# A change to a kernel

A Trainium2 kernel in raw Bass. Each change is traced through the code before it is run; then its result is given, and at the end why.

## The inputs

From the reference program:

~~~python
kernel_name = 'mk_audio_tower_d1_tok_audfeat768_r4_106b0e'
~~~

The reference program's inputs, by name, type and shape:

~~~text
x: float32 [16, 750, 192]
L0_attn_Wq: float32 [192, 192]
L0_attn_bq: float32 [192]
L0_attn_Wk: float32 [192, 192]
L0_attn_bk: float32 [192]
L0_attn_Wv: float32 [192, 192]
L0_attn_bv: float32 [192]
L0_attn_Wp: float32 [192, 192]
L0_attn_bp: float32 [192]
L0_ffn_weights_in: float32 [21, 192]
L0_ffn_weights_out: float32 [21, 192]
~~~

## The kernel

This version passes the check below. Parts that the changes do not touch are left out, as marked.

~~~python
import concourse.bass as bass
from concourse import mybir
from contextlib import ExitStack
def audio_tower_kernel(nc, x, Wq, bq, Wk, bk, Wv, bv, Wp, bp, W_in, W_out, out):
    F32, F32R = mybir.dt.float32, mybir.dt.float32r
    ALU = mybir.AluOpType
    ACT = mybir.ActivationFunctionType
    AX = mybir.AxisListType
    NBATCH, ROWS, D = x.shape
    SEGMENT, DILATION = 128, 2
    SEGTOK = SEGMENT // DILATION
    NTOK = -(-ROWS // SEGMENT) * SEGTOK
    P = 128
    NT = NTOK // P
    LAST = (ROWS - (NT - 1) * P * DILATION + DILATION - 1) // DILATION
    HD = 16
    HEADS = D // HD
    CH = D // 2
    GH = CH // HD
    NODES = W_in.shape[0]
    XD = D + NODES
    LEAVES = 32
    PAIRS = NBATCH // 2
    BANK = 512
    PAD = 256
    SCALE = float(D) ** -0.5
    EPS = 1e-5
    TREE_STEPS = 11
    A0 = 128
    B0 = D - A0
    CONSTANTS = 11
    STEPS_AT_END = 5.0
    ctx = ExitStack()
    with ctx:
        def sb(name, shape, dt=F32):
            return ctx.enter_context(nc.sbuf_tensor(name, shape, dt))
        def sem(name):
            return ctx.enter_context(nc.semaphore(name))
        ident = sb("ident", [P, P])
        head_mask = sb("head_mask", [CH, CH])
        w_nat = sb("w_nat", [CH, 3, 2, 2 * A0])
        w_hi = sb("w_hi", [P, 2, 3 * D], F32R)
        w_lo = sb("w_lo", [P, 2, 3 * D], F32R)
        wp_nat = sb("wp_nat", [CH, 2, D])
        wp_ext = sb("wp_ext", [CH, 2, XD])
        w_in = sb("w_in", [NODES, D])
        w_in_sum = sb("w_in_sum", [NODES, 1])
# ... lines 48 to 56 left out
        bp_col = sb("bp_col", [CH, 2])
        bp_row = sb("bp_row", [1, XD])
        head_share = sb("head_share", [1, CH])
        bv_diag = sb("bv_diag", [CH, 2, CH])
        m_const = sb("m_const", [CH, 2, XD])
        w_out_raw = sb("w_out_raw", [P, D])
        w_out_round = sb("w_out_round", [P, D], F32R)
        w_out_split = sb("w_out_split", [P, D], F32R)
        minus_half = sb("minus_half", [P, NT])
        x_tok = [sb(f"x_tok{i}", [P, NT, XD + 1]) for i in range(2)]
        x_ch = sb("x_ch", [CH, 2, NT, P + NODES])
        s_max = sb("s_max", [P, NT])
        seg_p = sb("seg_p", [P, NT, SEGTOK])
        seg_pt = sb("seg_pt", [P, NT, P])
        seg_rz = sb("seg_rz", [P, NT])
        h_ext = [sb(f"h_ext{i}", [P, NT, XD]) for i in range(2)]
        stats1 = sb("stats1", [P, NT, 6])
        moments1 = sb("moments1", [P, NT, 2])
# ... lines 75 to 92 left out
        kv = sb("kv", [CH, 2, CH])
        mix = sb("mix", [CH, 2, XD])
        h2_ext = sb("h2_ext", [P, 2, NT, XD])
        stats2 = sb("stats2", [P, NT, 6])
        moments2 = sb("moments2", [P, NT, 2])
# ... lines 98 to 101 left out
        reach = sb("reach", [P, 2 * NT, NODES])
        tail1 = sb("tail1", [P, 2 * NT])
        tail2 = sb("tail2", [P, 2 * NT])
        coef = sb("coef", [P, 2 * NT, LEAVES])
        coef_split = sb("coef_split", [P, 2 * NT, 4 * LEAVES])
        coef_t = sb("coef_t", [P, 2, NT * P], F32R)
        kept = sb("kept", [P, NT, D])
        result = sb("result", [P, 2 * NT, D])
        psum = ctx.enter_context(nc.psum_tensor("psum", [P, 8 * BANK], F32))
        def bank(b, n=1):
            return psum[:, b * BANK:(b + n) * BANK]
        def tiles_in(b, width):
            return bank(b, 2).rearrange("p (t c) -> p t c", c=PAD)[:, 0:NT, 0:width]
        yt_ps = [bank(b) for b in (5, 0)]
        x_ch_ps = [bank(6 + c) for c in range(2)]
        k_ps = [bank(3 + c) for c in range(2)]
        qv_ps = bank(5, 3).rearrange("p (t c) -> p t c", c=BANK)
        SW = P + NODES
        s_ps = bank(0)[:, 0:NT * SW].rearrange("p (t c) -> p t c", c=SW)
        coef_ps = [bank(b) for b in (6, 7)]
        k_tok_ps = bank(3, 2).rearrange("p (g x) -> p g x", x=BANK)[:, :, 0:NT * CH].rearrange("p g (t c) -> p t g c", c=CH)
        seg_pt_ps = bank(0)[0:SEGTOK, 0:NT * P].rearrange("p (t c) -> p t c", c=P)
        kv_ps = bank(5)[0:CH, 0:2 * CH].rearrange("p (g c) -> p g c", c=CH)
        ffn_ps = bank(5, 3).rearrange("p (t c) -> p t c", c=PAD)[:, :, 0:D]
        h_ps = tiles_in(1, XD + 1)
        q_ch_ps = [bank(3 + c) for c in range(2)]
        mix_ps = bank(5)[0:CH, 0:2 * XD].rearrange("p (g c) -> p g c", c=XD)
        out_ps = tiles_in(1, XD)
        w_ps = bank(3, 3).rearrange("p (m c) -> p m c", c=BANK)[:, :, 0:2 * D].rearrange("p m (a o) -> p a m o", a=2)
        wp_ps = bank(2)[0:CH, 0:2 * D].rearrange("p (g c) -> p g c", g=2)
        router_ps = bank(0)[0:CH, 0:2 * NODES].rearrange("p (g n) -> p g n", g=2)
        wp_router_ps = bank(1)[0:CH, 0:2 * NODES].rearrange("p (g n) -> p g n", g=2)
        bp_router_ps = bank(1)[0:1, 2 * NODES:3 * NODES]
        m_const_ps = bank(3)[0:CH, 0:2 * XD].rearrange("p (g c) -> p g c", g=2)
        ident_built, const_built, tiles_cleared = sem("ident_built"), sem("const_built"), sem("tiles_cleared")
        w_in_loaded, w_loaded, wp_loaded = sem("w_in_loaded"), sem("w_loaded"), sem("wp_loaded")
        biases_loaded, w_out_loaded = sem("biases_loaded"), sem("w_out_loaded")
        w_transposed, wp_transposed, router_transposed = sem("w_transposed"), sem("wp_transposed"), sem("router_transposed")
        w_in_centred, router_ready, w_high_done = sem("w_in_centred"), sem("router_ready"), sem("w_high_done")
        wp_router_done, setup_dve = sem("wp_router_done"), sem("setup_dve")
        wp_ready, m_const_done, const_ready = sem("wp_ready"), sem("m_const_done"), sem("const_ready")
        x_loaded = [sem("x_loaded0"), sem("x_loaded1")]
        x_ch_done, x_ch_copied = sem("x_ch_done"), sem("x_ch_copied")
        s_done, s_max_done, x_router_copied, s_shifted = sem("s_done"), sem("s_max_done"), sem("x_router_copied"), sem("s_shifted")
        seg_exp_done, seg_pt_done, seg_pt_copied = sem("seg_exp_done"), sem("seg_pt_done"), sem("seg_pt_copied")
        h_done, seg_rz_done, h_copied = sem("h_done"), sem("seg_rz_done"), sem("h_copied")
        stats1_done, moments1_done, var1_done, rstd1_done = sem("stats1_done"), sem("moments1_done"), sem("var1_done"), sem("rstd1_done")
        y_done, y_twice_done = sem("y_done"), sem("y_twice_done")
        yt_done, yt_high_done = sem("yt_done"), sem("yt_high_done")
        yt_low_done = sem("yt_low_done")
        k_done, k_max_done, k_neg_done, k_shift_done = sem("k_done"), sem("k_max_done"), sem("k_neg_done"), sem("k_shift_done")
        k_exp_done, k_tok_done, k_tok_copied, k_rsum_done = sem("k_exp_done"), sem("k_tok_done"), sem("k_tok_copied"), sem("k_rsum_done")
        qv_done, v_copied = sem("qv_done"), sem("v_copied")
        q_max_done, q_shifted, q_exp_done, q_sum_done, q_rsum_done, q_norm0_done, q_norm1_done = (
            sem("q_max_done"), sem("q_shifted"), sem("q_exp_done"), sem("q_sum_done"), sem("q_rsum_done"), sem("q_norm0_done"), sem("q_norm1_done"))
        q_ch_done, q_ch_copied = sem("q_ch_done"), sem("q_ch_copied")
        kv_done, kv_masked, mix_done, mix_ready = sem("kv_done"), sem("kv_masked"), sem("mix_done"), sem("mix_ready")
        out_done, h2_done = sem("out_done"), sem("h2_done")
        stats2_done, moments2_done, var2_done, rstd2_done, logits_done = (
            sem("stats2_done"), sem("moments2_done"), sem("var2_done"), sem("rstd2_done"), sem("logits_done"))
        gelu_done, coef_high_done, coef_done = sem("gelu_done"), sem("coef_high_done"), sem("coef_done")
        tree_step = sem("tree_step")
        coef_t_done, coef_t_copied, ffn_done, result_done = sem("coef_t_done"), sem("coef_t_copied"), sem("ffn_done"), sem("result_done")
        wait_passed = sem("wait_passed")
        tokens_kept = sem("tokens_kept")
        stored = sem("stored")
        def wait(eng, semaphore, count):
            if not (isinstance(count, int) and count <= 0):
                eng.wait_ge(semaphore, count)
        def wait_first(eng, semaphore, count):
            eng.wait_ge(semaphore, count)
            eng.nop().then_inc(wait_passed, 1)
        def schedule(eng, slot, looped=PAIRS - 1):
            slot(None, None, (0, 0), None)
            slot(None, (0, 0), (0, 1), None)
            slot((0, 0), (0, 1), (1, 0), None)
            slot((0, 1), (1, 0), (1, 1), None)
            slot((1, 0), (1, 1), (2, 0), 0)
            slot((1, 1), (2, 0), (2, 1), 0)
            with eng.Fori(2, looped) as j:
                slot((j, 0), (j, 1), (j + 1, 0), j - 1)
                slot((j, 1), (j + 1, 0), (j + 1, 1), j - 1)
            for j in range(looped, PAIRS - 1):
                slot((j, 0), (j, 1), (j + 1, 0), j - 1)
                slot((j, 1), (j + 1, 0), (j + 1, 1), j - 1)
            last = PAIRS - 1
            slot((last, 0), (last, 1), None, last - 1)
            slot((last, 1), None, None, last - 1)
            slot(None, None, None, last)
        def stages(b, pair):
            tree = pair if b is None or b[1] == 0 else None
            products = pair if b is None or b[1] == 1 else None
            return tree, products
        def number(batch):
            return 2 * batch[0] + batch[1]
        def ended_before(b, pair):
            if b is None:
                return None if pair is None else (PAIRS - 1, 1)
            if b[1] == 1:
                return b[0], 0
            return None if isinstance(b[0], int) and b[0] == 0 else (b[0] - 1, 1)
        def seg_half(s):
            return slice(s * SEGTOK, (s + 1) * SEGTOK)
        def is_ahead(batch):
            return batch[1] == 1
        def next_ahead(m):
            return None if m is None or m[1] == 1 else (m[0], 1)
        def normalise_queries(vec, g):
            h = slice(g * CH, (g + 1) * CH)
            return vec.tensor_tensor(q_norm[:, :, h].rearrange("p t (h c) -> p t h c", c=HD),
                                     q_exp[:, :, h].rearrange("p t (h c) -> p t h c", c=HD),
                                     q_rsum[:, :, g * GH:(g + 1) * GH].unsqueeze(3).to_broadcast([P, NT, GH, HD]), ALU.mult)
# ... lines 214 to 218 left out
        def _(sp):
            def load_x(batch):
                j, p = batch
                rows = x[bass.ds(number(batch), 1), :, :].rearrange("a r c -> (a r) c")
                whole = rows[0:(NT - 1) * P * DILATION, :].rearrange("(t q s) c -> q t s c", q=P, s=DILATION)
                sp.dma_start(x_tok[p][:, 0:NT - 1, 0:D], whole[:, :, 0, :]).then_inc(x_loaded[p], 16)
                rest = rows[(NT - 1) * P * DILATION:ROWS, :].rearrange("(q s) c -> q s c", s=DILATION)
                sp.dma_start(x_tok[p][0:LAST, NT - 1, 0:D], rest[:, 0, :]).then_inc(x_loaded[p], 16)
            sp.dma_start(w_in[:, :], W_in).then_inc(w_in_loaded, 16)
            sp.wait_ge(tiles_cleared, 2)
            load_x((0, 0))
            sp.dma_start(wp_nat[:, :, :], Wp.rearrange("(h o) i -> o h i", h=2)).then_inc(wp_loaded, 16)
            for col, b in ((bp_col, bp), (bv_col, bv), (bk_col, bk)):
                sp.dma_start(col[:, :], b.rearrange("(g c) -> c g", g=2),
                             allow_slow_non_contiguous=True).then_inc(biases_loaded, 16)
            sp.dma_start(bp_row[0:1, 0:D], bp.rearrange("(a c) -> a c", a=1)).then_inc(biases_loaded, 16)
            load_x((0, 1))
            sp.wait_ge(tiles_cleared, 4)
            for part in (0, 32):
                sp.dma_start(bq_raw[part:part + 1, :], bq.rearrange("(a c) -> a c", a=1)).then_inc(biases_loaded, 16)
            first = NODES // 2
            for s in range(4):
                at = s * LEAVES
                sp.dma_start(w_out_raw[at:at + NODES - 1, :], W_out[1:NODES, :]).then_inc(w_out_loaded, 16)
                sp.dma_start(w_out_raw[at + NODES - 1:at + NODES - 1 + NODES - first, :],
                             W_out[NODES - 1:NODES, :].to_broadcast([NODES - first, D])).then_inc(w_out_loaded, 16)
            def store(pair):
                sp.wait_ge(result_done, 2 * (pair + 1))
                dst = out[bass.ds(2 * pair, 2), :, :].rearrange("a (t q) c -> q (a t) c", q=P)
                sp.dma_start(dst, result[:, :, :]).then_inc(stored, 16)
            def slot(b, n, m, pair):
                if n is not None and not (isinstance(n[0], int) and n[0] + 1 >= PAIRS):
                    sp.wait_ge(h_done, number(n) + 1)
                    load_x((n[0] + 1, n[1]))
                if stages(b, pair)[1] is not None:
                    store(pair)
            schedule(sp, slot, looped=PAIRS - 2)
            sp.wait_ge(stored, 16 * PAIRS)
        @block.gpsimd
        def _(pool):
            for i in range(2):
                nc.gpsimd.memset(x_tok[i][:, NT - 1, 0:D], 0.0).then_inc(tiles_cleared, 1)
            nc.gpsimd.memset(ident[:, :], 0.0).then_inc(const_built, 1)
            nc.gpsimd.memset(head_mask[:, :], float(HD) ** -0.5).then_inc(const_built, 1)
            pool.wait_ge(const_built, 2)
            nc.gpsimd.affine_select(out=ident[:, :], in_=ident[:, :], compare_op=ALU.not_equal, fill=1.0,
                                    base=0, pattern=[[-1, P]], channel_multiplier=1).then_inc(ident_built, 1)
# ... lines 266 to 268 left out
            nc.gpsimd.affine_select(out=heads, in_=heads, compare_op=ALU.is_ge, fill=0.0, base=0,
                                    pattern=[[-HD, GH], [0, HD]], channel_multiplier=1).then_inc(const_built, 1)
            pool.wait_ge(const_built, 3)
            nc.gpsimd.affine_select(out=heads, in_=heads, compare_op=ALU.is_ge, fill=0.0, base=HD - 1,
                                    pattern=[[HD, GH], [0, HD]], channel_multiplier=-1).then_inc(const_built, 1)
            nc.gpsimd.memset(seg_pt[:, :, :], 0.0).then_inc(const_built, 1)
            for i in range(2):
                nc.gpsimd.memset(x_tok[i][:, :, XD:XD + 1], 1.0).then_inc(const_built, 1)
            nc.gpsimd.memset(ones_r[:, :].bitcast(F32), 1.0).then_inc(const_built, 1)
            nc.gpsimd.memset(head_share[:, :], 1.0 / HEADS).then_inc(const_built, 1)
            nc.gpsimd.memset(minus_half[:, :], -0.5).then_inc(const_built, 1)
            nc.gpsimd.memset(coef[:, :, :], 0.0).then_inc(const_built, 1)
            pool.wait_ge(const_built, CONSTANTS)
            HALF = NODES // 2
            flat_logits = logits[:, :, :, :].rearrange("p b t n -> p (b t) n")
            def step(pair, k, instruction):
                instruction.then_inc(tree_step, 1)
                wait_first(pool, tree_step, TREE_STEPS * pair + k if isinstance(pair, int) else pair * TREE_STEPS + k)
            def twice(a):
                return a.unsqueeze(3).to_broadcast([P, 2 * NT, a.shape[2], 2])
            child = reach[:, :, 1:NODES].rearrange("p t (n c) -> p t n c", c=2)
            def tree_paths(pair):
                wait_first(pool, logits_done, 2 * pair + 2)
                nc.gpsimd.tensor_scalar(child[:, :, :, 1], flat_logits[:, :, 0:HALF], 0.0, None, ALU.is_gt)
                step(pair, 1, nc.gpsimd.tensor_scalar(child[:, :, :, 0], flat_logits[:, :, 0:HALF], 0.0, None, ALU.is_le))
                for k, (lo, hi) in enumerate(((3, 7), (7, 15), (15, NODES))):
                    kids = reach[:, :, lo:hi].rearrange("p t (n c) -> p t n c", c=2)
                    step(pair, 2 + k, nc.gpsimd.tensor_tensor(kids, kids, twice(reach[:, :, (lo - 1) // 2:(hi - 1) // 2]), ALU.mult))
                step(pair, 5, nc.gpsimd.tensor_tensor(tail1[:, :], reach[:, :, HALF], reach[:, :, 5], ALU.add))
                step(pair, 6, nc.gpsimd.tensor_tensor(tail2[:, :], tail1[:, :], reach[:, :, 6], ALU.add))
            def tree_coefficients(pair):
                pool.wait_ge(gelu_done, pair + 1)
                wait(pool, coef_done, pair)
                head = coef[:, :, 0:NODES - 1].rearrange("p t (n c) -> p t n c", c=2)
                step(pair, 7, nc.gpsimd.tensor_tensor(head, child, twice(gelu[:, :, 0:HALF]), ALU.mult))
                step(pair, 8, nc.gpsimd.tensor_tensor(reach[:, :, NODES - 1], reach[:, :, NODES - 1], tail2[:, :], ALU.add))
                step(pair, 9, nc.gpsimd.tensor_tensor(coef[:, :, NODES - 1:NODES - 1 + NODES - HALF], reach[:, :, HALF:NODES],
                                                      gelu[:, :, HALF:NODES], ALU.mult))
                step(pair, 10, nc.gpsimd.tensor_scalar(tail1[:, :], gelu[:, :, NODES - 1], STEPS_AT_END, None, ALU.mult))
                step(pair, 11, nc.gpsimd.tensor_tensor(coef[:, :, LEAVES - 2], coef[:, :, LEAVES - 2], tail1[:, :], ALU.add))
            def second_moments(b):
                wait_first(pool, moments2_done, NT * (number(b) + 1))
                nc.gpsimd.tensor_scalar(var2[:, :], moments2[:, :, 1], EPS, None, ALU.add).then_inc(var2_done, 1)
                pool.wait_ge(var2_done, number(b) + 1)
                nc.gpsimd.tensor_tensor(rstd2[:, :], var2[:, :], minus_half[:, :], ALU.pow).then_inc(rstd2_done, 1)
                pool.wait_ge(rstd2_done, number(b) + 1)
                wait(pool, gelu_done, b[0])
                nc.gpsimd.tensor_tensor(logits[:, b[1], :, :], h2_ext[:, b[1], :, D:XD],
                                        rstd2[:, :].unsqueeze(2).to_broadcast([P, NT, NODES]),
                                        ALU.mult).then_inc(logits_done, 1)
            def slot(b, n, m, pair):
                tree, _ = stages(b, pair)
                if tree is not None:
                    wait_first(pool, h2_done, 2 * (2 * tree + 1))
                    if not (isinstance(tree, int) and tree == 0):
                        wait_first(pool, result_done, 2 * tree)
                    nc.gpsimd.tensor_copy(kept[:, :, :], h2_ext[:, 0, :, 0:D]).then_inc(tokens_kept, 1)
# ... lines 326 to 335 left out
                if b is not None:
                    pool.wait_ge(q_rsum_done, number(b) + 1)
                    wait(pool, q_ch_done, 2 * number(b))
                    normalise_queries(nc.gpsimd, 1).then_inc(q_norm1_done, 1)
                if n is not None:
                    wait_first(pool, y_done, NT * (number(n) + 1))
                    nc.gpsimd.tensor_copy(y[:, :, D:2 * A0], y[:, :, A0:D]).then_inc(y_twice_done, 1)
                if tree is not None:
                    tree_coefficients(tree)
            schedule(pool, slot)
        @block.scalar
        def _(act):
            for i, w in enumerate((Wq, Wv, Wk)):
                rows = w.rearrange("(h o) i -> o h i", h=2)
                act.dma_start(w_nat[:, i, :, 0:D], rows).then_inc(w_loaded, 16)
                act.dma_start(w_nat[:, i, :, D:2 * A0], rows[:, :, A0:D]).then_inc(w_loaded, 16)
            def copy_tokens(batch):
                for c in range(2):
                    act.wait_ge(x_ch_done, 2 * number(batch) + c + 1)
                    nc.scalar.activation(x_ch[:, c, :, 0:P],
                                         x_ch_ps[c][0:CH, 0:NT * P].rearrange("p (t c) -> p t c", c=P),
                                         ACT.Copy).then_inc(x_ch_copied, 1)
            def coefficients_high(pair):
                act.wait_ge(tree_step, TREE_STEPS * (pair + 1))
                nc.scalar.activation(coef4[:, :, :, 0, :], coef_twice, ACT.Copy).then_inc(coef_high_done, 1)
            def slot(b, n, m, pair):
                tree, products = stages(b, pair)
                if b is not None:
                    for c in range(2):
                        act.wait_ge(yt_done, 2 * number(b) + c + 1)
                        nc.scalar.activation(yt[:, c, :], yt_ps[c][:, 0:NT * P], ACT.Copy).then_inc(yt_high_done, 1)
                if m is not None and not is_ahead(m):
                    copy_tokens(m)
                if n is None and m is not None:
                    act.wait_ge(w_transposed, 1)
                    for a in range(2):
                        nc.scalar.activation(w_hi[:, a, :].rearrange("p (m o) -> p m o", m=3), w_ps[:, a],
                                             ACT.Copy).then_inc(w_high_done, 1)
                if n is not None:
                    act.wait_ge(seg_rz_done, number(n) + 1)
                    for t in range(NT):
                        nc.scalar.activation(h_ext[n[1]][:, t, :], h_ps[:, t, 0:XD], ACT.Copy,
                                             scale=seg_rz[:, t:t + 1]).then_inc(h_copied, 1)
                if products is not None and b is not None:
                    coefficients_high(pair)
                if b is not None:
                    act.wait_ge(k_shift_done, number(b) + 1)
                    for g in range(2):
                        nc.scalar.activation(k_exp[:, g, :], k_ps[g][0:CH, 0:NT * P], ACT.Exp,
                                             bias=k_shift[:, g:g + 1],
                                             accum_out=k_sum[:, g:g + 1]).then_inc(k_exp_done, 1)
                if b is not None:
                    act.wait_ge(q_shifted, NT * number(b) + NT - 1)
                    nc.scalar.activation(v_tok[:, 0:NT - 1, :], qv_ps[:, 0:NT - 1, D:2 * D], ACT.Copy).then_inc(v_copied, 1)
                    act.wait_ge(k_tok_done, number(b) + 1)
                    nc.scalar.activation(k_tok[:, :, :].rearrange("p t (g c) -> p t g c", c=CH), k_tok_ps,
                                         ACT.Copy).then_inc(k_tok_copied, 1)
                    act.wait_ge(q_shifted, NT * (number(b) + 1))
                    nc.scalar.activation(v_tok[:, NT - 1, :], qv_ps[:, NT - 1, D:2 * D], ACT.Copy).then_inc(v_copied, 1)
                    nc.scalar.activation(q_exp[:, :, :], q_exp[:, :, :], ACT.Exp).then_inc(q_exp_done, 1)
                if tree is not None:
                    act.wait_ge(logits_done, 2 * pair + 2)
                    nc.scalar.activation(gelu[:, :, :], logits[:, :, :, :].rearrange("p b t n -> p (b t) n"),
                                         ACT.Gelu).then_inc(gelu_done, 1)
                if products is not None and b is None:
                    coefficients_high(pair)
                if b is not None:
                    for g in range(2):
                        act.wait_ge(q_ch_done, 2 * number(b) + g + 1)
                        nc.scalar.activation(q_ch[:, g, :], q_ch_ps[g][0:CH, 0:NT * P], ACT.Copy).then_inc(q_ch_copied, 1)
                if products is not None:
                    for i in range(2):
                        act.wait_ge(coef_t_done, 2 * pair + i + 1)
                        nc.scalar.activation(coef_t[:, i, :], coef_ps[i][:, 0:NT * P], ACT.Copy).then_inc(coef_t_copied, 1)
                if m is not None:
                    act.wait_ge(s_shifted, 2 * (number(m) + 1))
                    nc.scalar.activation(seg_p[:, :, :], seg_p[:, :, :], ACT.Exp, scale=SCALE).then_inc(seg_exp_done, 1)
                if next_ahead(m) is not None:
                    copy_tokens(next_ahead(m))
                if m is not None:
                    if n is None:
                        act.wait_ge(const_built, CONSTANTS)
                    act.wait_ge(seg_pt_done, number(m) + 1)
                    for s in range(2):
                        h = seg_half(s)
                        nc.scalar.activation(seg_pt[h, :, h], seg_pt_ps[:, :, h], ACT.Copy).then_inc(seg_pt_copied, 1)
            schedule(act, slot)
        @block.vector
        def _(dve):
            steps = [0]
            def step(instruction):
                steps[0] += 1
                instruction.then_inc(setup_dve, 1)
                dve.wait_ge(setup_dve, steps[0])
            dve.wait_ge(w_in_loaded, 16)
            step(nc.vector.tensor_reduce(w_in_sum[:, :], w_in[:, :], AX.X, ALU.add))
            step(nc.vector.tensor_scalar(w_in_mean[:, :], w_in_sum[:, :], 1.0 / D, None, ALU.mult))
            nc.vector.tensor_scalar(w_in_c[:, :], w_in[:, :], w_in_mean[:, 0:1], None, ALU.subtract).then_inc(w_in_centred, 1)
            dve.wait_ge(router_transposed, 1)
            nc.vector.tensor_copy(x_ch[:, :, :, P:P + NODES],
                                  router_ps.unsqueeze(2).to_broadcast([CH, 2, NT, NODES])).then_inc(router_ready, 1)
            nc.vector.tensor_copy(router[:, :, :], router_ps).then_inc(router_ready, 1)
            def split_weights():
                for a in range(2):
                    dve.wait_ge(w_high_done, 2)
                    step(nc.vector.tensor_tensor(w_lo[:, a, :].rearrange("p (m o) -> p m o", m=3), w_ps[:, a],
                                                 w_hi[:, a, :].bitcast(F32).rearrange("p (m o) -> p m o", m=3), ALU.subtract))
            def extend_projection():
                dve.wait_ge(wp_transposed, 1)
                step(nc.vector.tensor_copy(wp_ext[:, :, 0:D], wp_ps))
                dve.wait_ge(wp_router_done, 1)
                step(nc.vector.tensor_copy(wp_ext[:, :, D:XD], wp_router_ps))
                dve.wait_ge(biases_loaded, 16 * 6)
                step(nc.vector.tensor_copy(bp_row[0:1, D:XD], bp_router_ps))
                for g in range(2):
                    step(nc.vector.tensor_scalar(bv_diag[:, g, :], head_mask[:, :], bv_col[:, g:g + 1], None, ALU.mult))
                nc.vector.nop().then_inc(wp_ready, 1)
            def finish_constants():
                step(nc.vector.tensor_copy(bq_round[:, :], bq_raw[:, :]))
                step(nc.vector.tensor_copy(bq_split[0:32, :], bq_round[0:32, :].bitcast(F32)))
                step(nc.vector.tensor_tensor(bq_split[32:64, :], bq_raw[32:64, :], bq_round[32:64, :].bitcast(F32), ALU.subtract))
                dve.wait_ge(m_const_done, 1)
                step(nc.vector.tensor_copy(m_const[:, :, :], m_const_ps))
                nc.vector.nop().then_inc(const_ready, 1)
                dve.wait_ge(w_out_loaded, 16 * 8)
                step(nc.vector.tensor_copy(w_out_round[:, :], w_out_raw[:, :]))
                step(nc.vector.tensor_copy(w_out_split[0:64, :], w_out_round[0:64, :].bitcast(F32)))
                step(nc.vector.tensor_tensor(w_out_split[64:P, :], w_out_raw[64:P, :], w_out_round[64:P, :].bitcast(F32), ALU.subtract))
                nc.vector.nop().then_inc(const_ready, 1)
            def by_head(a):
                return a.rearrange("p t (h c) -> p t h c", c=HD)
            def moments(source, stats, stats_done, result_, result_done_, count):
                for t in range(NT):
                    nc.vector.bn_stats(stats[:, t, :], source[:, t, 0:D]).then_inc(stats_done, 1)
                wait_first(dve, stats_done, NT * count)
                for t in range(NT):
                    nc.vector.bn_aggr(result_[:, t, :], stats[:, t, :]).then_inc(result_done_, 1)
            def slot(b, n, m, pair):
                nb = None if b is None else number(b)
                nn = None if n is None else number(n)
                _, products = stages(b, pair)
                nm = None if m is None else number(m)
                def add_residual(first, end):
                    dve.wait_ge(out_done, NT * nb + end)
                    nc.vector.tensor_tensor(h2_ext[:, b[1], first:end, :], out_ps[:, first:end, :], h_ext[b[1]][:, first:end, :],
                                            ALU.add).then_inc(h2_done, 1)
                def normalise():
                    dve.wait_ge(rstd1_done, nn + 1)
                    wait(dve, yt_done, 2 * nn)
                    for t in range(NT):
                        nc.vector.tensor_scalar(y[:, t, 0:D], h_ext[n[1]][:, t, 0:D], moments1[:, t, 0:1], rstd1[:, t:t + 1],
                                                ALU.subtract, ALU.mult).then_inc(y_done, 1)
                def shift_queries(t):
                    dve.wait_ge(qv_done, NT * nb + t + 1)
                    q_ps = qv_ps[:, t, 0:D].rearrange("p (h c) -> p h c", c=HD)
                    nc.vector.tensor_reduce(q_max[:, t, :], q_ps, AX.X, ALU.max).then_inc(q_max_done, 1)
                    dve.wait_ge(q_max_done, NT * nb + t + 1)
                    nc.vector.tensor_tensor(q_exp[:, t, :].rearrange("p (h c) -> p h c", c=HD), q_ps,
                                            q_max[:, t, :].unsqueeze(2).to_broadcast([P, HEADS, HD]),
                                            ALU.subtract).then_inc(q_shifted, 1)
                if b is not None:
                    dve.wait_ge(yt_high_done, 2 * nb + 1)
                    nc.vector.tensor_tensor(yt[:, 2, :], yt_ps[0][:, 0:NT * P], yt[:, 0, :].bitcast(F32),
                                            ALU.subtract).then_inc(yt_low_done, 1)
                    dve.wait_ge(yt_high_done, 2 * nb + 2)
                    low = yt[B0:P, 1, :]
                    nc.vector.tensor_tensor(low, yt_ps[1][B0:P, 0:NT * P], low.bitcast(F32), ALU.subtract).then_inc(yt_low_done, 1)
                if n is not None:
                    dve.wait_ge(h_done, nn + 1)
                    nc.vector.reciprocal(seg_rz[:, :], h_ps[:, :, XD]).then_inc(seg_rz_done, 1)
                ended = ended_before(b, pair)
                if ended is not None:
                    dve.wait_ge(h2_done, 2 * (number(ended) + 1))
                    moments(h2_ext[:, ended[1]], stats2, stats2_done, moments2, moments2_done, number(ended) + 1)
                if b is not None:
                    for g in range(2):
                        dve.wait_ge(k_done, 2 * nb + g + 1)
                        nc.vector.tensor_reduce(k_max[:, g:g + 1], k_ps[g][0:CH, 0:NT * P], AX.X, ALU.max).then_inc(k_max_done, 1)
                    dve.wait_ge(k_max_done, 2 * (nb + 1))
                    nc.vector.scalar_tensor_tensor(k_neg[:, :], k_max[:, :], -1.0, bk_col[:, :],
                                                   ALU.mult, ALU.subtract).then_inc(k_neg_done, 1)
                    dve.wait_ge(k_neg_done, nb + 1)
                    nc.vector.tensor_tensor(k_shift[:, :], k_neg[:, :], bk_col[:, :], ALU.add).then_inc(k_shift_done, 1)
                    wait(dve, q_norm0_done, nb)
                    wait(dve, q_norm1_done, nb)
                    for t in range(NT):
                        shift_queries(t)
                if n is not None:
                    dve.wait_ge(h_copied, NT * (nn + 1))
                    moments(h_ext[n[1]], stats1, stats1_done, moments1, moments1_done, nn + 1)
                if b is not None:
                    dve.wait_ge(q_exp_done, nb + 1)
                    nc.vector.tensor_reduce(q_sum[:, :, :], by_head(q_exp[:, :, :]), AX.X, ALU.add).then_inc(q_sum_done, 1)
                    dve.wait_ge(kv_done, nb + 1)
                    nc.vector.tensor_tensor(kv[:, :, :], kv_ps, head_mask[:, :].unsqueeze(1).to_broadcast([CH, 2, CH]),
                                            ALU.mult).then_inc(kv_masked, 1)
                    dve.wait_ge(q_sum_done, nb + 1)
                    nc.vector.reciprocal(q_rsum[:, :, :], q_sum[:, :, :]).then_inc(q_rsum_done, 1)
                    dve.wait_ge(q_rsum_done, nb + 1)
                    wait(dve, q_ch_done, 2 * nb)
                    normalise_queries(nc.vector, 0).then_inc(q_norm0_done, 1)
                    nc.vector.reciprocal(k_rsum[:, :], k_sum[:, :]).then_inc(k_rsum_done, 1)
                if products is not None:
                    dve.wait_ge(coef_high_done, pair + 1)
                    nc.vector.tensor_tensor(coef4[:, :, :, 1, :], coef_twice, coef4_f[:, :, :, 0, :],
                                            ALU.subtract).then_inc(coef_done, 1)
                if n is not None and products is None:
                    normalise()
                if b is not None:
                    dve.wait_ge(mix_done, nb + 1)
                    dve.wait_ge(k_rsum_done, nb + 1)
                    for g in range(2):
                        nc.vector.scalar_tensor_tensor(mix[:, g, :], mix_ps[:, g, :], k_rsum[:, g:g + 1], m_const[:, g, :],
                                                       ALU.mult, ALU.add).then_inc(mix_ready, 1)
                if m is not None:
                    dve.wait_ge(s_done, NT * (nm + 1))
                    for s in range(2):
                        h = seg_half(s)
                        nc.vector.tensor_reduce(s_max[h, :], s_ps[h, :, h], AX.X, ALU.max).then_inc(s_max_done, 1)
                    nc.vector.tensor_copy(x_tok[m[1]][:, :, D:XD], s_ps[:, :, P:P + NODES]).then_inc(x_router_copied, 1)
                    dve.wait_ge(s_max_done, 2 * (nm + 1))
                    for s in range(2):
                        h = seg_half(s)
                        nc.vector.tensor_tensor(seg_p[h, :, :], s_ps[h, :, h],
                                                s_max[h, :].unsqueeze(2).to_broadcast([SEGTOK, NT, SEGTOK]),
                                                ALU.subtract).then_inc(s_shifted, 1)
                if n is not None and products is not None:
                    normalise()
                if products is not None:
                    dve.wait_ge(ffn_done, pair + 1)
                    dve.wait_ge(tokens_kept, pair + 1)
                    wait(dve, stored, pair * 16)
                    nc.vector.tensor_tensor(result[:, 0:NT, :], ffn_ps[:, 0:NT], kept[:, :, :], ALU.add).then_inc(result_done, 1)
                    nc.vector.tensor_tensor(result[:, NT:2 * NT, :], ffn_ps[:, NT:2 * NT], h2_ext[:, 1, :, 0:D],
                                            ALU.add).then_inc(result_done, 1)
                if n is None and m is not None:
                    split_weights()
                    dve.wait_ge(const_built, CONSTANTS)
                if b is not None:
                    wait(dve, logits_done, nb - 1)
                    if b[1] == 0:
                        wait(dve, tokens_kept, b[0])
                    else:
                        wait(dve, result_done, 2 * b[0])
                    add_residual(0, NT - 1)
                if b is not None:
                    add_residual(NT - 1, NT)
                if n is None and m is not None:
                    extend_projection()
                if b is None and n is not None:
                    finish_constants()
            schedule(dve, slot)
        @block.tensor
        def _(pe):
            pe.wait_ge(ident_built, 1)
            pe.wait_ge(w_in_centred, 1)
            for g in range(2):
                last = nc.tensor.transpose(router_ps[:, g, :], w_in_c[:, g * CH:(g + 1) * CH], ident[0:NODES, 0:NODES])
            last.then_inc(router_transposed, 1)
            def transpose_weights():
                pe.wait_ge(w_loaded, 16 * 6)
                for i in range(3):
                    for a in range(2):
                        for h in range(2):
                            last_ = nc.tensor.transpose(w_ps[:, a, i, h * CH:(h + 1) * CH],
                                                        w_nat[:, i, h, a * A0:(a + 1) * A0], ident[0:CH, 0:CH])
                last_.then_inc(w_transposed, 1)
            def project_router():
                pe.wait_ge(wp_loaded, 16)
                for e in range(2):
                    for h in range(2):
# ... lines 607 to 618 left out
            def mix_biases():
                pe.wait_ge(wp_ready, 1)
                for g in range(2):
                    nc.tensor.matmul(m_const_ps[:, g, :], bv_diag[:, g, :], wp_ext[:, g, :], start=True, stop=False)
                    last_ = nc.tensor.matmul(m_const_ps[:, g, :], head_share[0:1, :], bp_row[0:1, :], start=False, stop=True)
                last_.then_inc(m_const_done, 1)
            HIGH_A, B_CHUNK, LOW_A = range(3)
            passes = [(HIGH_A, w_hi, 0), (HIGH_A, w_lo, 0), (LOW_A, w_hi, 0), (B_CHUNK, w_hi, 1), (B_CHUNK, w_lo, 1)]
            def transposes(out_, tiles, width):
                for t, tile in enumerate(tiles):
                    last_ = nc.tensor.transpose(out_[0:width, t * P:(t + 1) * P], tile, ident[:, :])
                return last_
            def slot(b, n, m, pair):
# ... lines 632 to 635 left out
                def keys(g):
                    for i, (c, w, a) in enumerate(passes):
                        if g == 0 and i == 0:
                            pe.wait_ge(yt_high_done, 2 * nb + 1)
                        if g == 0 and c == LOW_A:
                            pe.wait_ge(yt_low_done, 2 * nb + 1)
                        if g == 0 and c == B_CHUNK:
                            pe.wait_ge(yt_low_done, 2 * nb + 2)
                        at = 2 * D + g * CH
                        last_ = nc.tensor.matmul(k_ps[g][0:CH, 0:NT * P], w[:, a, at:at + CH], yt[:, c, :],
                                                 start=(i == 0), stop=(i == len(passes) - 1))
                    last_.then_inc(k_done, 1)
                def queries_and_values(t):
                    for i, (c, w, a) in enumerate(passes):
                        last_ = nc.tensor.matmul(qv_ps[:, t, 0:2 * D], yt[:, c, t * P:(t + 1) * P], w[:, a, 0:2 * D],
                                                 start=(i == 0), stop=(i == len(passes) - 1))
                        if i == 0:
                            nc.tensor.matmul(qv_ps[:, t, 0:D], ones_r[:, :], bq_split[:, :],
                                             start=False, stop=False, skip_group_check=True)
                    last_.then_inc(qv_done, 1)
                def token_transposes(batch):
                    pe.wait_ge(x_loaded[batch[1]], 32 * (batch[0] + 1))
                    for c in range(2):
                        transposes(x_ch_ps[c], [x_tok[batch[1]][:, t, c * CH:(c + 1) * CH] for t in range(NT)],
                                   CH).then_inc(x_ch_done, 1)
                def scores(t):
                    for c in range(2):
                        last_ = nc.tensor.matmul(s_ps[:, t, :], x_ch[:, c, t, 0:P], x_ch[:, c, t, :],
                                                 start=(c == 0), stop=(c == 1))
                    last_.then_inc(s_done, 1)
                def mixed(t):
                    for g in range(2):
                        last_ = nc.tensor.matmul(out_ps[:, t, :], q_ch[:, g, t * P:(t + 1) * P], mix[:, g, :],
                                                 start=(g == 0), stop=(g == 1))
                    last_.then_inc(out_done, 1)
                if b is not None:
                    pe.wait_ge(y_twice_done, nb + 1)
                    if isinstance(b[0], int) and nb == 0:
                        pe.wait_ge(const_ready, 1)
                    if b[1] == 0:
                        wait(pe, result_done, 2 * (b[0] - 1))
                    transposes(yt_ps[0], [y[:, t, 0:A0] for t in range(NT)], P).then_inc(yt_done, 1)
                    if n is not None:
                        pe.wait_ge(seg_pt_copied, 2 * (nn + 1))
                    transposes(yt_ps[1], [y[:, t, A0:2 * A0] for t in range(NT)],
                               P).then_inc(yt_done, 1)
                if m is not None and not is_ahead(m):
                    token_transposes(m)
                if n is None and m is not None:
                    transpose_weights()
                if n is not None:
                    if b is None:
                        pe.wait_ge(const_built, CONSTANTS)
                        pe.wait_ge(wp_ready, 1)
                    pe.wait_ge(seg_pt_copied, 2 * (nn + 1))
                    pe.wait_ge(x_router_copied, nn + 1)
                    wait(pe, h2_done, 2 * (nn - 1))
                    for t in range(NT):
                        last_ = nc.tensor.matmul(h_ps[:, t, :], seg_pt[:, t, :], x_tok[n[1]][:, t, :], start=True, stop=True)
                    last_.then_inc(h_done, 1)
                if b is not None:
                    keys(0)
                    keys(1)
                    if m is not None:
                        pe.wait_ge(x_ch_copied, 2 * (nm + 1))
                    for t in range(NT):
                        queries_and_values(t)
                if m is not None:
                    if n is None:
                        pe.wait_ge(router_ready, 2)
                    pe.wait_ge(x_ch_copied, 2 * (nm + 1))
                if b is not None:
                    for g in range(2):
                        pe.wait_ge(k_exp_done, 2 * nb + g + 1)
                        for t in range(NT):
                            last_ = nc.tensor.transpose(k_tok_ps[:, t, g, :], k_exp[:, g, t * P:(t + 1) * P],
                                                        ident[0:CH, 0:CH])
                    last_.then_inc(k_tok_done, 1)
                if m is not None:
                    scores(0)
                    scores(1)
                if b is not None:
                    pe.wait_ge(k_tok_copied, nb + 1)
                    pe.wait_ge(v_copied, 2 * (nb + 1))
                    for g in range(2):
                        h = slice(g * CH, (g + 1) * CH)
                        for t in range(NT):
                            last_ = nc.tensor.matmul(kv_ps[:, g, :], v_tok[:, t, h], k_tok[:, t, h],
                                                     start=(t == 0), stop=(t == NT - 1))
                    last_.then_inc(kv_done, 1)
                if m is not None:
                    scores(2)
                if b is not None:
                    pe.wait_ge(kv_masked, nb + 1)
                    for g in range(2):
                        last_ = nc.tensor.matmul(mix_ps[:, g, :], kv[:, g, :], wp_ext[:, g, :], start=True, stop=True)
                    last_.then_inc(mix_done, 1)
                    for g in range(2):
                        pe.wait_ge((q_norm0_done, q_norm1_done)[g], nb + 1)
                        transposes(q_ch_ps[g], [q_norm[:, t, g * CH:(g + 1) * CH] for t in range(NT)], CH).then_inc(q_ch_done, 1)
                ahead = next_ahead(m)
                if ahead is not None:
                    token_transposes(ahead)
                if products is not None:
                    pe.wait_ge(coef_done, pair + 1)
                    for i in range(2):
                        transposes(coef_ps[i], [coef_split[:, i * NT + t, :] for t in range(NT)], P).then_inc(coef_t_done, 1)
                if b is not None:
                    pe.wait_ge(q_ch_copied, 2 * (nb + 1))
                    pe.wait_ge(mix_ready, 2 * (nb + 1))
                    if n is not None:
                        pe.wait_ge(h_copied, NT * (nn + 1))
                    mixed(0)
                if products is not None:
                    pe.wait_ge(coef_t_copied, 2 * pair + 2)
                    if isinstance(pair, int) and pair == 0:
                        pe.wait_ge(const_ready, 2)
                    if b is not None:
                        pe.wait_ge(mix_ready, 2 * (nb + 1))
                    for t in range(2 * NT):
                        last_ = nc.tensor.matmul(ffn_ps[:, t, :], coef_t[:, t // NT, t % NT * P:(t % NT + 1) * P], w_out_split[:, :],
                                                 start=True, stop=True)
                    last_.then_inc(ffn_done, 1)
                if b is not None:
                    mixed(1)
                if n is None and m is not None:
                    project_router()
                if b is None and n is not None:
                    mix_biases()
                if m is not None:
                    wait_first(pe, seg_exp_done, nm + 1)
                    for t in range(NT):
                        last_ = nc.tensor.transpose(seg_pt_ps[:, t, :], seg_p[:, t, :], ident[:, :])
                    last_.then_inc(seg_pt_done, 1)
# ... lines 770 to 773 left out
_INS = ["x", "L0_attn_Wq", "L0_attn_bq", "L0_attn_Wk", "L0_attn_bk", "L0_attn_Wv", "L0_attn_bv", "L0_attn_Wp",
        "L0_attn_bp", "L0_ffn_weights_in", "L0_ffn_weights_out"]
def kernel(**inputs):
# ... lines 777 to 782 left out
    for name in _INS:
        a = _np.ascontiguousarray(inputs[name])
        arrays[f"in_{name}_dram"] = a
        args.append(nc.dram_tensor(f"in_{name}_dram", a.shape, _mybir.dt.from_np(a.dtype), kind="ExternalInput").ap())
    batches, rows, width = inputs["x"].shape
    tokens = -(-rows // 128) * 64
    args.append(nc.dram_tensor("out_0_dram", (batches, tokens, width), _mybir.dt.float32, kind="ExternalOutput").ap())
# ... lines 790 to 793 left out
~~~

## The check

Each version is built for the chip and then run in the instruction-level simulator with its race detector on. The run must end, and the outputs must be finite and agree with the reference within bounds. A version can fail by a data race, a semaphore race, a deadlock, NaN or inf, wrong values, a read of memory that it has not written, or a refusal by the build. The simulator fills memory that was never written with NaN and refuses most reads of bytes that still belong to an earlier tile.

## Change 1, to the kernel above

~~~diff
--- before.py
+++ after.py
@@ -132,7 +132,7 @@
         router_ps = bank(0)[0:CH, 0:2 * NODES].rearrange("p (g n) -> p g n", g=2)
         wp_router_ps = bank(1)[0:CH, 0:2 * NODES].rearrange("p (g n) -> p g n", g=2)
         bp_router_ps = bank(1)[0:1, 2 * NODES:3 * NODES]
-        m_const_ps = bank(3)[0:CH, 0:2 * XD].rearrange("p (g c) -> p g c", g=2)
+        m_const_ps = bank(7)[0:CH, 0:2 * XD].rearrange("p (g c) -> p g c", g=2)
         ident_built, const_built, tiles_cleared = sem("ident_built"), sem("const_built"), sem("tiles_cleared")
         w_in_loaded, w_loaded, wp_loaded = sem("w_in_loaded"), sem("w_loaded"), sem("wp_loaded")
         biases_loaded, w_out_loaded = sem("biases_loaded"), sem("w_out_loaded")
@@ -366,11 +366,6 @@
                         nc.scalar.activation(yt[:, c, :], yt_ps[c][:, 0:NT * P], ACT.Copy).then_inc(yt_high_done, 1)
                 if m is not None and not is_ahead(m):
                     copy_tokens(m)
-                if n is None and m is not None:
-                    act.wait_ge(w_transposed, 1)
-                    for a in range(2):
-                        nc.scalar.activation(w_hi[:, a, :].rearrange("p (m o) -> p m o", m=3), w_ps[:, a],
-                                             ACT.Copy).then_inc(w_high_done, 1)
                 if n is not None:
                     act.wait_ge(seg_rz_done, number(n) + 1)
                     for t in range(NT):
@@ -419,6 +414,11 @@
                     for s in range(2):
                         h = seg_half(s)
                         nc.scalar.activation(seg_pt[h, :, h], seg_pt_ps[:, :, h], ACT.Copy).then_inc(seg_pt_copied, 1)
+                if n is None and m is not None:
+                    act.wait_ge(w_transposed, 1)
+                    for a in range(2):
+                        nc.scalar.activation(w_hi[:, a, :].rearrange("p (m o) -> p m o", m=3), w_ps[:, a],
+                                             ACT.Copy).then_inc(w_high_done, 1)
             schedule(act, slot)
         @block.vector
         def _(dve):
@@ -441,6 +441,7 @@
                     step(nc.vector.tensor_tensor(w_lo[:, a, :].rearrange("p (m o) -> p m o", m=3), w_ps[:, a],
                                                  w_hi[:, a, :].bitcast(F32).rearrange("p (m o) -> p m o", m=3), ALU.subtract))
             def extend_projection():
+                dve.wait_ge(const_built, CONSTANTS)
                 dve.wait_ge(wp_transposed, 1)
                 step(nc.vector.tensor_copy(wp_ext[:, :, 0:D], wp_ps))
                 dve.wait_ge(wp_router_done, 1)
@@ -523,6 +524,8 @@
                 if n is not None:
                     dve.wait_ge(h_copied, NT * (nn + 1))
                     moments(h_ext[n[1]], stats1, stats1_done, moments1, moments1_done, nn + 1)
+                if b is None and n is not None:
+                    split_weights()
                 if b is not None:
                     dve.wait_ge(q_exp_done, nb + 1)
                     nc.vector.tensor_reduce(q_sum[:, :, :], by_head(q_exp[:, :, :]), AX.X, ALU.add).then_inc(q_sum_done, 1)
@@ -568,9 +571,6 @@
                     nc.vector.tensor_tensor(result[:, 0:NT, :], ffn_ps[:, 0:NT], kept[:, :, :], ALU.add).then_inc(result_done, 1)
                     nc.vector.tensor_tensor(result[:, NT:2 * NT, :], ffn_ps[:, NT:2 * NT], h2_ext[:, 1, :, 0:D],
                                             ALU.add).then_inc(result_done, 1)
-                if n is None and m is not None:
-                    split_weights()
-                    dve.wait_ge(const_built, CONSTANTS)
                 if b is not None:
                     wait(dve, logits_done, nb - 1)
                     if b[1] == 0:
@@ -681,8 +681,6 @@
                                P).then_inc(yt_done, 1)
                 if m is not None and not is_ahead(m):
                     token_transposes(m)
-                if n is None and m is not None:
-                    transpose_weights()
                 if n is not None:
                     if b is None:
                         pe.wait_ge(const_built, CONSTANTS)
@@ -733,6 +731,8 @@
                     for g in range(2):
                         pe.wait_ge((q_norm0_done, q_norm1_done)[g], nb + 1)
                         transposes(q_ch_ps[g], [q_norm[:, t, g * CH:(g + 1) * CH] for t in range(NT)], CH).then_inc(q_ch_done, 1)
+                if n is None and m is not None:
+                    transpose_weights()
                 ahead = next_ahead(m)
                 if ahead is not None:
                     token_transposes(ahead)
~~~

### Trace

1. Hunks in order:
 - `m_const_ps` moves from bank 3 to bank 7, `[0:CH, 0:2*XD]`.
 - ACT's `w_hi` copies of `w_ps` (wait `w_transposed`, inc `w_high_done`) move from early slot 0 to its end.
 - `extend_projection` gains `dve.wait_ge(const_built, CONSTANTS)`.
 - `split_weights()` moves from DVE slot 0 to slot 1, after `moments(...)`; the `const_built` wait beside it goes.
 - PE's `transpose_weights()` (w_ps, banks 3-5) moves in slot 0 from after `token_transposes(m)` to before the ahead transposes.

2. Shapes. `rows[:, :, A0:D]` filling `D:2*A0` gives D=192, CH=96. `scores(0..2)` gives NT=3. The coef columns fit NODES=21, so XD=213. `m_const_ps` needs 426 columns and fits one 512-column bank. `n is None and m is not None` holds only in slot 0; `b is None and n is not None` only in slot 1. Both lie outside `Fori`.

3. PE slot 0: `token_transposes((0,0))` to banks 6,7; wait `x_ch_copied` 2; scores to bank 0; then `transpose_weights` waits `w_loaded` 96 and writes 3,4,5. Those six DMAs are issued at the top of ACT. Ahead (0,1) goes to banks 6,7, whose earlier contents were copied (`x_ch_copied` 2). Then `project_router`, `seg_exp_done` 1, `seg_pt_ps` in bank 0. Nothing earlier used banks 3-5, so the write is free.

4. Does ACT slot 0 deadlock? It does `copy_tokens((0,0))`, waits `s_shifted` 2, exponentiates, copies (0,1) on `x_ch_done` 4, waits `const_built` 11 and `seg_pt_done` 1, then `w_transposed` 1. PE reaches `seg_pt_done` needing `seg_exp_done` 1 (given already) and loads. Neither `transpose_weights` nor the ahead transposes needs `w_high_done`. No cycle here.

5. DVE slot 0: `s_done` 3, `s_shifted` 2, then `extend_projection`. `const_built` counts 11 on Pool: two memsets, the selects and later memsets, none waiting on DVE. `head_mask` is read for `bv_diag` after that wait. `wp_transposed` and `wp_router_done` come from PE's `project_router`, partly left out; the printed part waits only `wp_loaded`, and its remaining waits cannot be checked. `wp_ready` follows.

6. Does moving the split spoil `setup_dve`? `steps[0]` counts in trace order: extend's steps, then split's two, then finish's, each waiting for its own total on the same engine. The counts agree with execution order, since slots 0 and 1 each run once.

7. Slot 1, cycle test: PE waits `wp_ready`, `seg_pt_copied` 2, `x_router_copied` 1, writes h in banks 1,2. DVE waits `h_done` 1, gives `seg_rz_done`; ACT, past its `w_hi` copies, gives `h_copied` 3; DVE takes moments, then waits `w_high_done` 2, which ACT issued before those h copies. It splits, normalises, and goes to `s_done` 6. PE's `scores` of (0,1) wait only `x_ch_copied` 4. Progress holds.

8. Can a PE write meet the late reads of banks 3-5? PE slot 1 writes banks 1,2 (h), 0 (scores, `seg_pt_ps`) and 7 (`mix_biases`). With the constants in bank 3 this would have collided with the DVE split; bank 7 avoids it. ACT's reads are finished before DVE's by `dve.wait_ge(w_high_done, 2)`, so those two engines do not share the banks in time either.

9. Bank 7 now: the prior contents are (0,1) channels. `pe.wait_ge(x_ch_copied, 2 * (nm + 1))`, value 4, precedes `mix_biases`, so ACT's read is over. Slot 1 has no `token_transposes`, as `is_ahead((0,1))` is true and `next_ahead` is None. Each g pair of matmuls finishes before the next `start=True`, so clearing the bank's bits loses nothing. DVE reads after `m_const_done` 1.

10. Reuse in slot 2: can `token_transposes((1,0))` overwrite bank 7, or `yt_ps[0]` overwrite bank 5, early? Before both, PE passes `const_ready` 1 since nb=0. DVE raises it on a nop. The Trainium skill warns that a nop is no completion signal, but `step` already waited on the completion of the split and of the `m_const` copy. Both banks are therefore released, and keys writing banks 3,4 come later still.

11. `keys(0)` reads `w_hi` and `w_lo`: `w_hi` is ordered through `w_high_done`, DVE and `const_ready`; `w_lo` through the `step` waits. `finish_constants` still precedes `const_ready`, and `mix_biases` reads `wp_ext`, `bv_diag` after `wp_ready`.

12. Lost side effects of DVE's earlier wait: does slot 1 overwrite `seg_p` during PE's transposes? `s_done` 6 follows them in PE order. `x_tok[1][:, :, D:XD]` is disjoint from the ones column. Operand kinds are unchanged: one PSUM input per DVE op, fp32 transposes.

13. No fault remains in the printed lines. The riskiest access is the DVE read of banks 3-5 in slot 1, closed against slot 2 by `const_ready` 1 and within slot 1 by the move to bank 7. Passing is the forecast, with the unseen `project_router` lines as the remaining doubt.

Verdict before the run: it passes the check (chance of passing: 93 in 100).

### Result

The version passed the check.

## Why change 1 passed

A near version failed with a data race:

~~~text
PsumBankConflict: PSUM bank conflict (core 0): PE WRITE(psum) and the earlier Activation READ(psum) both use PSUM bank 3, partitions 0-31, and nothing orders them: the earlier instruction is Activation instruction #15 and engine PE is only synchronized with Activation instructions through #13.
Prior Instruction I-584 : ACT Activation out=[dt.float32r@w_hi_set+576:[[1152, 128], [1, 576]]] in=[dt.float32@psum_set+1728:[[4096, 128], [512, 3], [1, 192]], 0, 1, 0] func=ActivationFunctionType.Copy  update:S[w_high_done]++1
[cut]
~~~

From that version to this one:

~~~diff
--- before.py
+++ after.py
@@ -133,5 +133,5 @@
         wp_router_ps = bank(1)[0:CH, 0:2 * NODES].rearrange("p (g n) -> p g n", g=2)
         bp_router_ps = bank(1)[0:1, 2 * NODES:3 * NODES]
-        m_const_ps = bank(3)[0:CH, 0:2 * XD].rearrange("p (g c) -> p g c", g=2)
+        m_const_ps = bank(7)[0:CH, 0:2 * XD].rearrange("p (g c) -> p g c", g=2)
         ident_built, const_built, tiles_cleared = sem("ident_built"), sem("const_built"), sem("tiles_cleared")
         w_in_loaded, w_loaded, wp_loaded = sem("w_in_loaded"), sem("w_loaded"), sem("wp_loaded")
~~~

The riskiest access is the late read of `w_ps`, banks 3 to 5. ACT now copies it to `w_hi` at the end of slot 0, and DVE's `split_weights()` reads it in slot 1. PE reaches `mix_biases()` in slot 1 after waiting on `wp_ready`, `seg_pt_copied`, `x_router_copied` and `x_ch_copied`. ACT raises `seg_pt_copied` and `x_ch_copied` to the awaited values before it issues the `w_hi` copies. DVE raises `wp_ready` and `x_router_copied` in slot 0, where it no longer waits on `w_high_done`, and `extend_projection` no longer follows the split. Nothing printed therefore orders `mix_biases()` after either read.

`m_const_ps = bank(7)` keeps it right. Bank 7's last reader is ACT's copy of batch (0,1), covered by `pe.wait_ge(x_ch_copied, 2 * (nm + 1))`, value 4. Slot 2 reuses banks 5, 3, 4 and 7 only after `const_ready` 1, which follows the split and the `m_const` copy.

The near version differs only in `bank(3)`. Its message names PE's write against Activation #15, whose input `psum_set+1728` is 3·512+192, the second `w_hi` copy; PE was synchronized only through #13. In the original kernel DVE ran the split, after `w_high_done` 2, before `wp_ready`, so bank 3 was free.

The deciding rule, from the Trainium skill and the message, is that two engines' accesses to one bank and quadrant must be ordered.

On a chip. No chip run of this version is shown, and a pass in the simulator leaves that open.

The trace in hindsight. The forecast was right. Step 8 decided it: the constants "in bank 3 this would have collided with the DVE split; bank 7 avoids it". The message names the ACT copy rather than the DVE read; both were unordered there, and the DVE pair was not reported in the part shown. Steps 9 and 10 closed bank 7 before and after its new use, with `x_ch_copied` 4 and `const_ready` 1. Recounted: `const_built` 11, 2·213 = 426 columns, `s_done` 6. Step 5 left open the waits inside the partly omitted `project_router`; the pass settles that doubt for the simulator only.

To carry over. When readers of a PSUM bank are moved later, check whether each later writer of that bank still waits on something that shows those reads complete; a semaphore such as `wp_ready` may have covered them only through the old program order.
